# A change to a kernel

A Trainium2 kernel in Tile for eight cores. Each change is traced through the code before it is run; then its result is given, and at the end why.

## The inputs

The reference program's inputs, by name, type and shape, before any split over the cores:

~~~text
x: bfloat16 [32, 512, 64]
adj: bfloat16 [512, 512]
L0_gnn_weight_self: bfloat16 [64, 64]
L0_gnn_weight_neighbor: bfloat16 [64, 64]
L0_gnn_bias: bfloat16 [64]
L1_gnn_net_params: bfloat16 [8192]
L2_gnn_W: bfloat16 [64, 64]
L2_gnn_a: bfloat16 [128]
L3_gnn_Wh: bfloat16 [8, 64, 128]
L3_gnn_bh: bfloat16 [8, 128]
L3_gnn_W_out: bfloat16 [1024, 64]
L3_gnn_b_out: bfloat16 [64]
~~~

## The kernel

This version passes the check below.

~~~python
from concourse import mybir, bass
from concourse.masks import make_identity
F32 = mybir.dt.float32
BF = mybir.dt.bfloat16
F16 = mybir.dt.float16
AF = mybir.ActivationFunctionType
ALU = mybir.AluOpType
AX = mybir.AxisListType
P = 128
T = 4
N = 512
F = 64
H = 8
D = 128
NB = 4
BIG2 = -9000000000000000.0
BIG3 = -1e16
def input_shard_spec():
    return {"x": (("core_a", "core_b", "hbm"), None, None)}
def kernel(tc, ins, outs):
    nc = tc.nc
    V, S, G, PE = nc.vector, nc.scalar, nc.gpsimd, nc.tensor
    out = outs[0]
    with (
        tc.sbuf_pool(name="const", bufs=1) as cp,
        tc.sbuf_pool(name="state", bufs=1) as sp,
        tc.sbuf_pool(name="work", bufs=2) as wp,
        tc.sbuf_pool(name="small", bufs=4) as mp,
        tc.psum_pool(name="ps_s", bufs=3) as ps_s,
        tc.psum_pool(name="ps_t", bufs=2) as ps_t,
        tc.psum_pool(name="ps_a", bufs=2) as ps_a,
        tc.psum_pool(name="ps_o", bufs=1) as ps_o,
    ):
        S.preload_act_table_set("natural_log_exp_and_others")
        adjn = cp.tile([P, T, N], BF, name="adjn")
        nc.sync.dma_start(out=adjn[:], in_=ins["adj"][:, :].rearrange("(p t) m -> p t m", t=T))
        xin = cp.tile([P, NB, T, F], BF, name="xin")
        nc.scalar.dma_start(out=xin[:], in_=ins["x"][:, :, :].rearrange("b (p t) f -> p b t f", t=T))
        Wn = cp.tile([P, F], BF, name="Wn")
        Ws = cp.tile([P, F], BF, name="Ws")
        W1 = cp.tile([P, 2, F], BF, name="W1")
        npv = ins["L1_gnn_net_params"][:].rearrange("(l f g) -> f l g", l=2, f=F)
        W2 = cp.tile([F, 2, F], BF, name="W2")
        WhP = cp.tile([P, H // 2, D], BF, name="WhP")
        wv = ins["L3_gnn_Wh"][:, :, :].rearrange("(i two) c d -> two c i d", two=2)
        for h in range(2):
            sl = slice(h * F, (h + 1) * F)
            nc.sync.dma_start(out=Wn[sl, :], in_=ins["L0_gnn_weight_neighbor"][:, :])
            nc.sync.dma_start(out=Ws[sl, :], in_=ins["L0_gnn_weight_self"][:, :])
            nc.sync.dma_start(out=W1[sl, :, :], in_=npv)
            nc.sync.dma_start(out=WhP[sl, :, :], in_=wv[h])
            nc.scalar.dma_start(out=W2[:, h, :], in_=ins["L2_gnn_W"][:, :])
        b0 = cp.tile([1, 2, F], BF, name="b0")
        b0v = ins["L0_gnn_bias"][:].rearrange("(o f) -> o f", o=1)
        for h in range(2):
            nc.scalar.dma_start(out=b0[:, h, :], in_=b0v)
        a2 = cp.tile([F, 2], BF, name="a2")
        with nc.allow_non_contiguous_dma("small"):
            nc.scalar.dma_start(out=a2[:], in_=ins["L2_gnn_a"][:].rearrange("(k f) -> f k", k=2))
        bhn = cp.tile([H, D], BF, name="bhn")
        nc.scalar.dma_start(out=bhn[:], in_=ins["L3_gnn_bh"][:, :])
        Wout = cp.tile([P, H, F], BF, name="Wout")
        nc.scalar.dma_start(out=Wout[:], in_=ins["L3_gnn_W_out"][:, :].rearrange("(h d) f -> d h f", h=H))
        bout = cp.tile([P, F], BF, name="bout")
        nc.scalar.dma_start(out=bout[:], in_=ins["L3_gnn_b_out"][:].rearrange("(o f) -> o f", o=1).to_broadcast([P, F]))
        idf = cp.tile([P, P], F32, name="idf")
        make_identity(nc, idf[:])
        idb = cp.tile([P, P], BF, name="idb")
        V.tensor_copy(idb[:], idf[:])
        idh = cp.tile([P, P], F16, name="idh")
        V.tensor_copy(idh[:], idf[:])
        nid = cp.tile([P, P], BF, name="nid")
        V.tensor_scalar(nid[:], idf[:], BIG3, None, ALU.mult)
        ones = cp.tile([1, P], BF, name="ones")
        V.memset(ones[:], 1.0)
        eps = cp.tile([P, 1], F32, name="eps")
        V.memset(eps[:], 1e-5)
        def blockdiag(name, src, cols=F):
            t = cp.tile([P, 2, cols], BF, name=name)
            G.memset(t[:], 0.0)
            G.tensor_copy(t[0:F, 0, :], src[0:F, :])
            G.tensor_copy(t[F:P, 1, :], src[F:P, :])
            return t
        bWn = blockdiag("bWn", Wn)
        bWs = blockdiag("bWs", Ws)
        bW1 = [blockdiag("bW1%d" % i, W1[:, i, :]) for i in range(2)]
        adjp = cp.tile([P, T, N], BF, name="adjp")
        for t in range(T):
            V.tensor_copy(adjp[:, t, :].rearrange("p (j q) -> p j q", j=T),
                          adjn[:, t, :].rearrange("p (q j) -> p j q", j=T))
        adjT = cp.tile([P, T, N], BF, name="adjT")
        for j in range(T):
            pt = ps_t.tile([P, 2 * N], BF, name="pt")
            for t in range(T):
                PE.transpose(pt[:, t * P:(t + 1) * P], adjp[:, t, j * P:(j + 1) * P], idb[:])
            if j % 2:
                V.tensor_copy(adjT[:, j, :], pt[:, 0:N])
            else:
                S.copy(adjT[:, j, :], pt[:, 0:N])
        mask3 = cp.tile([P, T, N], F16, name="mask3")
        V.tensor_scalar(mask3[:], adjp[:], 0.0, None, ALU.is_equal)
        mask3b = cp.tile([P, T, N], BF, name="mask3b")
        V.tensor_copy(mask3b[:], mask3[:])
        adjm = cp.tile([P, T, N], BF, name="adjm")
        V.tensor_tensor(adjm[:], adjp[:], mask3b[:], ALU.add)
        mb2 = cp.tile([P, T, N], BF, name="mb2")
        V.tensor_scalar(mb2[:], adjp[:], 0.0, BIG2, ALU.is_le, ALU.mult)
        W2T = cp.tile([P, 2, F], BF, name="W2T")
        G.memset(W2T[:], 0.0)
        pt = ps_t.tile([P, 2 * N], BF, name="pt")
        PE.transpose(pt[:, 0:F], W2[:].rearrange("o k f -> o (k f)"), idb[0:F, 0:F])
        V.tensor_copy(W2T[0:F, 0, :], pt[0:F, 0:F])
        V.tensor_copy(W2T[F:P, 1, :], pt[F:P, 0:F])
        pa = ps_a.tile([P, N], F32, name="pa")
        PE.matmul(pa[:, 0:2], W2[:].rearrange("o k f -> o (k f)"), a2[:], start=True, stop=True)
        wa1 = cp.tile([P, 2], F16, name="wa1")
        V.memset(wa1[:], 0.0)
        V.tensor_copy(wa1[0:F, 0:1], pa[0:F, 0:1])
        V.tensor_copy(wa1[F:P, 1:2], pa[F:P, 0:1])
        wa2c = cp.tile([P, 1], F32, name="wa2c")
        V.tensor_copy(wa2c[:], pa[:, 1:2])
        wa2 = cp.tile([P, P], F16, name="wa2")
        V.tensor_copy(wa2[:], wa2c[:].to_broadcast([P, P]))
        bhT = cp.tile([P, H], F32, name="bhT")
        pt = ps_t.tile([P, 2 * N], BF, name="pt")
        PE.transpose(pt[:, 0:H], bhn[:], idb[0:H, 0:H])
        V.tensor_scalar(bhT[:], pt[:, 0:H], 0.99, None, ALU.mult)
        bhb = cp.tile([P, H], BF, name="bhb")
        V.tensor_copy(bhb[:], pt[:, 0:H])
        crow = cp.tile([1, F], BF, name="crow")
        pa = ps_a.tile([P, N], F32, name="pa")
        for h in range(H):
            PE.matmul(pa[0:1, 0:F], bhb[:, h:h + 1], Wout[:, h, :], start=(h == 0), stop=(h == H - 1))
        V.tensor_scalar(crow[:], pa[0:1, 0:F], 0.01, None, ALU.mult)
        M = cp.tile([P, H // 2, F], BF, name="M")
        A = cp.tile([F, H // 2, P], BF, name="A")
        for i in range(H // 2):
            pt = ps_t.tile([P, 2 * N], BF, name="pt")
            PE.transpose(pt[:, 0:P], WhP[:, i, :], idb[:])
            wt = wp.tile([P, P], BF, name="wt")
            V.tensor_copy(wt[:], pt[:, 0:P])
            pa = ps_a.tile([P, N], F32, name="pa")
            for h in range(2):
                sl = slice(h * F, (h + 1) * F)
                PE.matmul(pa[0:F, sl], wt[:, sl], wt[:, sl], start=True, stop=True)
            V.tensor_copy(A[:, i, :], pa[0:F, 0:P])
            pa = ps_a.tile([P, N], F32, name="pa")
            for h in range(2):
                sl = slice(h * F, (h + 1) * F)
                PE.matmul(pa[sl, 0:F], wt[:, sl], Wout[:, 2 * i + h, :], start=True, stop=True)
            V.tensor_scalar(M[:, i, :], pa[:, 0:F], 0.01, None, ALU.mult)
        rhs = [[cp.tile([P, 8, N], F16, name="rhs%d%d" % (k, e)) for e in range(2)] for k in range(2)]
        Z = [[cp.tile([P, N], BF, name="z%d%d" % (k, e)) for e in range(2)] for k in range(2)]
        for k in range(2):
            for e in range(2):
                dst = slice(F, P) if e == 0 else slice(0, F)
                rv = rhs[k][e][dst, :, :].rearrange("p (t o) n -> p t o n", o=2)
                for o in range(2):
                    nc.sync.dma_start(out=rv[:, :, o, :], in_=mask3[o * F:(o + 1) * F, :, :])
                lo = F if e == 0 else 0
                V.tensor_copy(Z[k][e][dst, :].rearrange("p (k n) -> p k n", n=F),
                              nid[dst, lo:lo + F].unsqueeze(1).to_broadcast([F, 8, F]))
        def layernorm(xv, hv, nb):
            g = nb * T
            s = mp.tile([P, g], F32, name="ln_s")
            V.tensor_reduce(s[:].rearrange("p (b t) -> p b t", t=T), xv, axis=AX.X, op=ALU.add)
            nm = mp.tile([P, g], F32, name="ln_m")
            V.tensor_scalar(nm[:], s[:], -1.0 / F, None, ALU.mult)
            c = wp.tile([P, g, F], F32, name="ln_c")
            cv = c[:].rearrange("p (b t) f -> p b t f", t=T)
            V.tensor_tensor(cv, xv, nm[:].rearrange("p (b t) -> p b t", t=T).unsqueeze(3).to_broadcast([P, nb, T, F]), ALU.add)
            sq = wp.tile([P, g, F], F32, name="ln_q")
            S.activation(sq[:], c[:], AF.Square)
            v = mp.tile([P, g], F32, name="ln_v")
            V.tensor_reduce(v[:], sq[:], axis=AX.X, op=ALU.add)
            lv = mp.tile([P, g], F32, name="ln_l")
            S.activation(lv[:], v[:], AF.Ln, bias=eps[:], scale=1.0 / F)
            r = mp.tile([P, g], F32, name="ln_r")
            S.activation(r[:], lv[:], AF.Exp, scale=-0.5)
            for b in range(nb):
                V.scalar_tensor_tensor(hv[:, b], c[:, b * T:(b + 1) * T, :], 0.0,
                                       r[:, b * T:(b + 1) * T].unsqueeze(2).to_broadcast([P, T, F]), ALU.max, ALU.mult)
        def transpose_pair(src, dst, idn, dt):
            pt = ps_t.tile([P, 2 * N], dt, name="pt")
            for t in range(T):
                PE.transpose(pt[:, t * P:(t + 1) * P], src[:, t, :], idn[:])
            V.tensor_copy(dst[:], pt[:, 0:N])
        def attend(p, rv):
            pts = wp.tile([P, T, T, P], F16, name="pts", bufs=2)
            for u in range(2):
                pt = ps_t.tile([P, 2 * N], F16, name="pt")
                for t in range(2):
                    for j in range(T):
                        PE.transpose(pt[:, (t * T + j) * P:(t * T + j + 1) * P], p[:, 2 * u + t, j * P:(j + 1) * P], idh[:])
                dv = pts[:, 2 * u:2 * u + 2, :, :].rearrange("p t j n -> p (t j n)")
                if u:
                    S.copy(dv, pt[:])
                else:
                    V.tensor_copy(dv, pt[:])
            po = ps_o.tile([P, T, F + 1], F32, name="po")
            for t in range(T):
                for j in range(T):
                    PE.matmul(po[:, t, :], pts[:, t, j, :], rv[:, j, :], start=(j == 0), stop=(j == T - 1))
            return po
        def normalise(po, dst):
            r = mp.tile([P, T], F32, name="rec")
            V.reciprocal(r[:], po[:, :, F])
            V.tensor_tensor(dst, po[:, :, 0:F], r[:].unsqueeze(2).to_broadcast([P, T, F]), ALU.mult)
        def adj_mul(h):
            pa = ps_a.tile([P, N], F32, name="pa")
            for j in range(T):
                PE.matmul(pa[:], h[:, j, :], adjT[:, j, :], start=(j == 0), stop=(j == T - 1))
            return pa
        def prologue(k):
            xv = xin[:, 2 * k:2 * k + 2]
            h = wp.tile([P, T, 2, F], F16, name="h")
            layernorm(xv, h[:].rearrange("p t b f -> p b t f"), 2)
            h2d = h[:].rearrange("p t b f -> p t (b f)")
            hT = wp.tile([P, N], F16, name="hT")
            transpose_pair(h2d, hT, idh, F16)
            pa = adj_mul(h2d)
            ts = wp.tile([P, N], F16, name="ts")
            S.copy(ts[:], pa[:])
            po = ps_a.tile([P, T, 2, F], F32, name="pa")
            for t in range(T):
                o = po[:, t].rearrange("p b f -> p (b f)")
                PE.matmul(o, hT[:, t * P:(t + 1) * P], bWs[:].rearrange("p b f -> p (b f)"), start=True, stop=False)
                PE.matmul(o, ts[:, t * P:(t + 1) * P], bWn[:].rearrange("p b f -> p (b f)"), start=False, stop=False)
                PE.matmul(o, ones[:], b0[:].rearrange("p b f -> p (b f)"), start=False, stop=True)
            x1 = sp.tile([P, 2, T, F], F32, name="x1_%d" % k)
            V.tensor_tensor(x1[:], xv, po[:].rearrange("p t b f -> p b t f"), ALU.add)
            h = wp.tile([P, T, 2, F], F16, name="h")
            layernorm(x1[:], h[:].rearrange("p t b f -> p b t f"), 2)
            pa = adj_mul(h[:].rearrange("p t b f -> p t (b f)"))
            ts = wp.tile([P, N], F16, name="ts")
            S.copy(ts[:], pa[:])
            po = ps_a.tile([P, T, 2, F], F32, name="pa")
            for t in range(T):
                PE.matmul(po[:, t].rearrange("p b f -> p (b f)"), ts[:, t * P:(t + 1) * P],
                          bW1[0][:].rearrange("p b f -> p (b f)"), start=True, stop=True)
            z = wp.tile([P, T, P], BF, name="z")
            S.activation(z[:], po[:].rearrange("p t b f -> p t (b f)"), AF.Relu)
            pa = adj_mul(z)
            tz = wp.tile([P, N], BF, name="tz")
            S.copy(tz[:], pa[:])
            po = ps_a.tile([P, T, 2, F], F32, name="pa")
            for t in range(T):
                PE.matmul(po[:, t].rearrange("p b f -> p (b f)"), tz[:, t * P:(t + 1) * P],
                          bW1[1][:].rearrange("p b f -> p (b f)"), start=True, stop=True)
            x2 = sp.tile([P, 2, T, F], F32, name="x2_%d" % k)
            for b in range(2):
                V.scalar_tensor_tensor(x2[:, b], po[:, :, b, :], 0.0, x1[:, b], ALU.max, ALU.add)
            h = wp.tile([P, T, 2, F], F16, name="h")
            layernorm(x2[:], h[:].rearrange("p t b f -> p b t f"), 2)
            hT = wp.tile([P, N], F16, name="hT")
            transpose_pair(h[:].rearrange("p t b f -> p t (b f)"), hT, idh, F16)
            po = ps_a.tile([P, T, 2, F], F32, name="pa")
            for t in range(T):
                PE.matmul(po[:, t].rearrange("p b f -> p (b f)"), hT[:, t * P:(t + 1) * P],
                          W2T[:].rearrange("p b f -> p (b f)"), start=True, stop=True)
            wh = wp.tile([P, 2, T, F + 1], F16, name="wh")
            G.memset(wh[:, :, :, F:F + 1], 1.0)
            S.copy(wh[:, :, :, 0:F].rearrange("p b t f -> p t b f"), po[:])
            pe1 = ps_a.tile([P, T, 2], F32, name="pa")
            for t in range(T):
                PE.matmul(pe1[:, t, :], hT[:, t * P:(t + 1) * P], wa1[:], start=True, stop=True)
            e1 = mp.tile([P, 2, T], F32, name="e1")
            V.tensor_copy(e1[:].rearrange("p b t -> p t b"), pe1[:])
            x3 = sp.tile([P, 2, T, F], F32, name="x3_%d" % k)
            for b in range(2):
                sl = slice(b * F, (b + 1) * F)
                pb = ps_a.tile([P, N], F32, name="pa")
                PE.matmul(pb[:], wa2[sl, :], hT[sl, :], start=True, stop=True)
                mx = mp.tile([P, T], F32, name="mx2")
                lg = [wp.tile([P, N], F32, name="sc", bufs=10) for t in range(T)]
                for t in range(T):
                    V.tensor_tensor_reduce(lg[t][:], pb[:], mb2[:, t, :], 1.0, -3.0e38, ALU.add, ALU.max, mx[:, t:t + 1])
                m1 = mp.tile([P, T], F32, name="m1")
                V.tensor_tensor(m1[:], mx[:], e1[:, b], ALU.add)
                m2 = mp.tile([P, T], F32, name="m2")
                V.scalar_tensor_tensor(m2[:], m1[:], 0.2, m1[:], ALU.mult, ALU.max)
                nm = mp.tile([P, T], F32, name="nm2")
                V.tensor_scalar(nm[:], m2[:], -1.0, None, ALU.mult)
                c1 = mp.tile([P, T], F32, name="c1")
                V.tensor_tensor(c1[:], e1[:, b], nm[:], ALU.add)
                c2 = mp.tile([P, T], F32, name="c2")
                V.scalar_tensor_tensor(c2[:], e1[:, b], 0.2, nm[:], ALU.mult, ALU.add)
                p = wp.tile([P, T, N], F16, name="p")
                pb2 = wp.tile([P, T, N], F16, name="p2", bufs=1)
                for t in range(T):
                    S.activation(p[:, t, :], lg[t][:], AF.Exp, bias=c1[:, t:t + 1])
                    S.activation(pb2[:, t, :], lg[t][:], AF.Exp, bias=c2[:, t:t + 1], scale=0.2)
                    V.tensor_tensor(p[:, t, :], p[:, t, :], pb2[:, t, :], ALU.max)
                o = attend(p, wh[:, b])
                hp = wp.tile([P, T, F], F32, name="hp")
                normalise(o, hp[:])
                mn = wp.tile([P, T, F], F32, name="mn")
                G.tensor_scalar(mn[:], hp[:], 0.0, None, ALU.min)
                S.activation(mn[:], mn[:], AF.Exp)
                V.scalar_tensor_tensor(x3[:, b], hp[:], 0.0, x2[:, b], ALU.max, ALU.add)
                V.scalar_tensor_tensor(x3[:, b], mn[:], -1.0, x3[:, b], ALU.add, ALU.add)
            return x3
        def softmax_rows(ps_tiles, p):
            mx = mp.tile([P, T], F32, name="mx")
            sc = [wp.tile([P, N], F32, name="sc", bufs=10) for t in range(T)]
            for t in range(T):
                V.tensor_tensor_reduce(sc[t][:], ps_tiles(t)[:], adjm[:, t, :], 1.0, -3.0e38, ALU.mult, ALU.max, mx[:, t:t + 1])
            nm = mp.tile([P, T], F32, name="nm")
            G.tensor_scalar(nm[:], mx[:], -1.0, None, ALU.mult)
            for t in range(T):
                S.activation(p[:, t, :], sc[t][:], AF.Exp, bias=nm[:, t:t + 1])
        def layer3(bi, x3):
            k = bi % 2
            h = wp.tile([P, T, F + 1], F16, name="h3")
            G.memset(h[:, :, F:F + 1], 1.0)
            layernorm(x3.unsqueeze(1), h[:, :, 0:F].unsqueeze(1), 1)
            hh = wp.tile([P, T, 2, F], F16, name="hh")
            G.tensor_copy(hh[:], h[:, :, 0:F].unsqueeze(2).to_broadcast([P, T, 2, F]))
            hT = wp.tile([P, N], F16, name="hT3")
            transpose_pair(hh[:].rearrange("p t b f -> p t (b f)"), hT, idh, F16)
            R = rhs[k]
            for e in range(2):
                sl = slice(e * F, (e + 1) * F)
                nc.sync.dma_start(out=R[e][sl, :, :], in_=hT[sl, :].unsqueeze(1).to_broadcast([F, 8, N]))
            cat = wp.tile([P, H, N], BF, name="cat")
            oTs = [wp.tile([P, N], F16, name="oT", bufs=8) for i in range(H // 2)]
            for i in range(H // 2):
                zz = Z[i % 2]
                pa = ps_a.tile([P, N], F32, name="pa")
                PE.matmul(pa[:], A[:, i, :], hT[0:F, :], start=True, stop=True)
                S.copy(zz[0][0:F, :], pa[0:F, :])
                V.tensor_copy(zz[1][F:P, :], pa[F:P, :])
                on = wp.tile([P, T, 2, F], F16, name="on")
                for e in range(2):
                    def scores(t, e=e):
                        pq = ps_s.tile([P, N], F32, name="pq")
                        for o in range(2):
                            blk = 2 * t + o
                            PE.matmul(pq[o * F:(o + 1) * F, :], zz[e][:, blk * F:(blk + 1) * F], R[e][:, blk, :], start=True, stop=True)
                        return pq
                    p = wp.tile([P, T, N], F16, name="p")
                    softmax_rows(scores, p)
                    po = attend(p, h)
                    normalise(po, on[:, :, e, :])
                oT = oTs[i]
                transpose_pair(on[:].rearrange("p t b f -> p t (b f)"), oT, idh, F16)
                for e in range(2):
                    sl = slice(e * F, (e + 1) * F)
                    pa = ps_a.tile([P, N], F32, name="pa")
                    PE.matmul(pa[:], WhP[sl, i, :], oT[sl, :], start=True, stop=True)
                    hd = 2 * i + e
                    S.activation(cat[:, hd, :], pa[:], AF.Relu, bias=bhT[:, hd:hd + 1], scale=0.99)
            ph = ps_a.tile([P, T, F], F32, name="pa")
            for t in range(T):
                tl = slice(t * P, (t + 1) * P)
                PE.matmul(ph[:, t, :], ones[:], crow[:], start=True, stop=False)
                for i in range(H // 2):
                    PE.matmul(ph[:, t, :], oTs[i][:, tl], M[:, i, :], start=False, stop=False)
                for hd in range(H):
                    PE.matmul(ph[:, t, :], cat[:, hd, tl], Wout[:, hd, :], start=False, stop=(hd == H - 1))
            hl = wp.tile([P, T, 3, F], BF, name="hl")
            V.tensor_copy(hl[:, :, 0, :], ph[:])
            V.tensor_tensor(hl[:, :, 1, :], ph[:], hl[:, :, 0, :], ALU.subtract)
            G.tensor_copy(hl[:, :, 2, :], hl[:, :, 0, :])
            hv = wp.tile([P, T, F + 1], BF, name="hv")
            G.memset(hv[:, :, F:F + 1], 1.0)
            G.tensor_copy(hv[:, :, 0:F], hl[:, :, 0, :])
            t1 = wp.tile([P, N], BF, name="t1")
            transpose_pair(hl[:, :, 0:2, :].rearrange("p t b f -> p t (b f)"), t1, idb, BF)
            t2 = wp.tile([P, N], BF, name="t2")
            transpose_pair(hl[:, :, 1:3, :].rearrange("p t b f -> p t (b f)"), t2, idb, BF)
            def scores2(t):
                pq = ps_s.tile([P, N], F32, name="pq")
                tl = slice(t * P, (t + 1) * P)
                PE.matmul(pq[:], nid[:], mask3b[:, t, :], start=True, stop=False)
                PE.matmul(pq[:], t1[0:F, tl], t1[0:F, :], start=False, stop=False)
                PE.matmul(pq[:], t1[:, tl], t2[:], start=False, stop=True)
                return pq
            p = wp.tile([P, T, N], F16, name="p")
            softmax_rows(scores2, p)
            po = attend(p, hv)
            y = wp.tile([P, T, F], F32, name="y")
            normalise(po, y[:])
            V.tensor_tensor(y[:], y[:], bout[:].unsqueeze(1).to_broadcast([P, T, F]), ALU.add)
            yl = wp.tile([P, T, F], F32, name="yl")
            V.scalar_tensor_tensor(yl[:], y[:], 0.01, y[:], ALU.mult, ALU.max)
            ob = wp.tile([P, T * F], BF, name="ob")
            V.tensor_tensor(ob[:].rearrange("p (t f) -> p t f", t=T), yl[:], x3, ALU.add)
            return ob
        ov = out[:, :, :].rearrange("(r b) (p t) f -> b p r (t f)", b=NB, t=T)
        for k in range(2):
            x3 = prologue(k)
            for b in range(2):
                ob = layer3(2 * k + b, x3[:, b])
                ev = wp.tile([P, 8, T * F], BF, name="ev")
                with tc.collective(replica_groups=[list(range(8))], shared_outs=[ev[:]], sems=1) as cc:
                    (recv,) = cc.sems
                    inc = cc.remote_dma_broadcast_einops(ev[:], ob[:], remote_sem=recv, repeat="R p f -> S p R f")
                    cc.wait_inc(recv, 16, acquire=[ev[:]])
                nc.sync.dma_start(out=ov[2 * k + b], in_=ev[:])
~~~

## The check

Each version is built for the chip and then run in the instruction-level simulator with its race detector on. The run must end, and the outputs must be finite and agree with the reference within bounds. A version can fail by a data race, a semaphore race, a deadlock, NaN or inf, wrong values, a read of memory that it has not written, or a refusal by the build. The simulator fills memory that was never written with NaN and refuses most reads of bytes that still belong to an earlier tile. Tile gives a tile its slot at its first write; tiles of one tag take their slots in the order in which the code first writes them, while other ready work may be reordered; a deadlock over slots is found when the kernel is built.

## Change 1, to the kernel above

~~~diff
--- before.py
+++ after.py
@@ -26,13 +26,12 @@
         tc.sbuf_pool(name="state", bufs=1) as sp,
         tc.sbuf_pool(name="work", bufs=2) as wp,
         tc.sbuf_pool(name="small", bufs=4) as mp,
-        tc.psum_pool(name="ps_s", bufs=3) as ps_s,
-        tc.psum_pool(name="ps_t", bufs=2) as ps_t,
+        tc.psum_pool(name="ps_s", bufs=5) as ps_s,
         tc.psum_pool(name="ps_a", bufs=2) as ps_a,
         tc.psum_pool(name="ps_o", bufs=1) as ps_o,
     ):
         S.preload_act_table_set("natural_log_exp_and_others")
-        adjn = cp.tile([P, T, N], BF, name="adjn")
+        adjn = wp.tile([P, T, N], BF, name="pts", bufs=3)
         nc.sync.dma_start(out=adjn[:], in_=ins["adj"][:, :].rearrange("(p t) m -> p t m", t=T))
         xin = cp.tile([P, NB, T, F], BF, name="xin")
         nc.scalar.dma_start(out=xin[:], in_=ins["x"][:, :, :].rearrange("b (p t) f -> p b t f", t=T))
@@ -90,14 +89,14 @@
                           adjn[:, t, :].rearrange("p (q j) -> p j q", j=T))
         adjT = cp.tile([P, T, N], BF, name="adjT")
         for j in range(T):
-            pt = ps_t.tile([P, 2 * N], BF, name="pt")
+            pt = ps_a.tile([P, 2 * N], BF, name="pa")
             for t in range(T):
                 PE.transpose(pt[:, t * P:(t + 1) * P], adjp[:, t, j * P:(j + 1) * P], idb[:])
             if j % 2:
                 V.tensor_copy(adjT[:, j, :], pt[:, 0:N])
             else:
                 S.copy(adjT[:, j, :], pt[:, 0:N])
-        mask3 = cp.tile([P, T, N], F16, name="mask3")
+        mask3 = wp.tile([P, T, N], F16, name="p", bufs=3)
         V.tensor_scalar(mask3[:], adjp[:], 0.0, None, ALU.is_equal)
         mask3b = cp.tile([P, T, N], BF, name="mask3b")
         V.tensor_copy(mask3b[:], mask3[:])
@@ -107,7 +106,7 @@
         V.tensor_scalar(mb2[:], adjp[:], 0.0, BIG2, ALU.is_le, ALU.mult)
         W2T = cp.tile([P, 2, F], BF, name="W2T")
         G.memset(W2T[:], 0.0)
-        pt = ps_t.tile([P, 2 * N], BF, name="pt")
+        pt = ps_a.tile([P, 2 * N], BF, name="pa")
         PE.transpose(pt[:, 0:F], W2[:].rearrange("o k f -> o (k f)"), idb[0:F, 0:F])
         V.tensor_copy(W2T[0:F, 0, :], pt[0:F, 0:F])
         V.tensor_copy(W2T[F:P, 1, :], pt[F:P, 0:F])
@@ -122,7 +121,7 @@
         wa2 = cp.tile([P, P], F16, name="wa2")
         V.tensor_copy(wa2[:], wa2c[:].to_broadcast([P, P]))
         bhT = cp.tile([P, H], F32, name="bhT")
-        pt = ps_t.tile([P, 2 * N], BF, name="pt")
+        pt = ps_a.tile([P, 2 * N], BF, name="pa")
         PE.transpose(pt[:, 0:H], bhn[:], idb[0:H, 0:H])
         V.tensor_scalar(bhT[:], pt[:, 0:H], 0.99, None, ALU.mult)
         bhb = cp.tile([P, H], BF, name="bhb")
@@ -135,7 +134,7 @@
         M = cp.tile([P, H // 2, F], BF, name="M")
         A = cp.tile([F, H // 2, P], BF, name="A")
         for i in range(H // 2):
-            pt = ps_t.tile([P, 2 * N], BF, name="pt")
+            pt = ps_a.tile([P, 2 * N], BF, name="pa")
             PE.transpose(pt[:, 0:P], WhP[:, i, :], idb[:])
             wt = wp.tile([P, P], BF, name="wt")
             V.tensor_copy(wt[:], pt[:, 0:P])
@@ -181,26 +180,31 @@
                 V.scalar_tensor_tensor(hv[:, b], c[:, b * T:(b + 1) * T, :], 0.0,
                                        r[:, b * T:(b + 1) * T].unsqueeze(2).to_broadcast([P, T, F]), ALU.max, ALU.mult)
         def transpose_pair(src, dst, idn, dt):
-            pt = ps_t.tile([P, 2 * N], dt, name="pt")
+            pt = ps_a.tile([P, 2 * N], dt, name="pa")
             for t in range(T):
                 PE.transpose(pt[:, t * P:(t + 1) * P], src[:, t, :], idn[:])
             V.tensor_copy(dst[:], pt[:, 0:N])
-        def attend(p, rv):
-            pts = wp.tile([P, T, T, P], F16, name="pts", bufs=2)
+        def transpose_p(p, dma):
+            pts = wp.tile([P, T * T, P], F16, name="pts", bufs=3)
+            if dma:
+                nc.sync.dma_start_transpose(out=pts[:], in_=p[:].rearrange("p t m -> p (t m)"))
+                return pts
             for u in range(2):
-                pt = ps_t.tile([P, 2 * N], F16, name="pt")
-                for t in range(2):
-                    for j in range(T):
-                        PE.transpose(pt[:, (t * T + j) * P:(t * T + j + 1) * P], p[:, 2 * u + t, j * P:(j + 1) * P], idh[:])
-                dv = pts[:, 2 * u:2 * u + 2, :, :].rearrange("p t j n -> p (t j n)")
+                pt = ps_s.tile([P, 2 * N], F16, name="pq")
+                for c in range(8):
+                    t, j = 2 * u + c // T, c % T
+                    PE.transpose(pt[:, c * P:(c + 1) * P], p[:, t, j * P:(j + 1) * P], idh[:])
+                dv = pts[:, 8 * u:8 * u + 8, :].rearrange("p c n -> p (c n)")
                 if u:
                     S.copy(dv, pt[:])
                 else:
                     V.tensor_copy(dv, pt[:])
+            return pts
+        def attend(pts, rv):
             po = ps_o.tile([P, T, F + 1], F32, name="po")
             for t in range(T):
                 for j in range(T):
-                    PE.matmul(po[:, t, :], pts[:, t, j, :], rv[:, j, :], start=(j == 0), stop=(j == T - 1))
+                    PE.matmul(po[:, t, :], pts[:, t * T + j, :], rv[:, j, :], start=(j == 0), stop=(j == T - 1))
             return po
         def normalise(po, dst):
             r = mp.tile([P, T], F32, name="rec")
@@ -267,89 +271,106 @@
             e1 = mp.tile([P, 2, T], F32, name="e1")
             V.tensor_copy(e1[:].rearrange("p b t -> p t b"), pe1[:])
             x3 = sp.tile([P, 2, T, F], F32, name="x3_%d" % k)
-            for b in range(2):
-                sl = slice(b * F, (b + 1) * F)
-                pb = ps_a.tile([P, N], F32, name="pa")
-                PE.matmul(pb[:], wa2[sl, :], hT[sl, :], start=True, stop=True)
-                mx = mp.tile([P, T], F32, name="mx2")
-                lg = [wp.tile([P, N], F32, name="sc", bufs=10) for t in range(T)]
-                for t in range(T):
-                    V.tensor_tensor_reduce(lg[t][:], pb[:], mb2[:, t, :], 1.0, -3.0e38, ALU.add, ALU.max, mx[:, t:t + 1])
-                m1 = mp.tile([P, T], F32, name="m1")
-                V.tensor_tensor(m1[:], mx[:], e1[:, b], ALU.add)
-                m2 = mp.tile([P, T], F32, name="m2")
-                V.scalar_tensor_tensor(m2[:], m1[:], 0.2, m1[:], ALU.mult, ALU.max)
-                nm = mp.tile([P, T], F32, name="nm2")
-                V.tensor_scalar(nm[:], m2[:], -1.0, None, ALU.mult)
-                c1 = mp.tile([P, T], F32, name="c1")
-                V.tensor_tensor(c1[:], e1[:, b], nm[:], ALU.add)
-                c2 = mp.tile([P, T], F32, name="c2")
-                V.scalar_tensor_tensor(c2[:], e1[:, b], 0.2, nm[:], ALU.mult, ALU.add)
-                p = wp.tile([P, T, N], F16, name="p")
-                pb2 = wp.tile([P, T, N], F16, name="p2", bufs=1)
-                for t in range(T):
-                    S.activation(p[:, t, :], lg[t][:], AF.Exp, bias=c1[:, t:t + 1])
-                    S.activation(pb2[:, t, :], lg[t][:], AF.Exp, bias=c2[:, t:t + 1], scale=0.2)
-                    V.tensor_tensor(p[:, t, :], p[:, t, :], pb2[:, t, :], ALU.max)
-                o = attend(p, wh[:, b])
-                hp = wp.tile([P, T, F], F32, name="hp")
-                normalise(o, hp[:])
-                mn = wp.tile([P, T, F], F32, name="mn")
-                G.tensor_scalar(mn[:], hp[:], 0.0, None, ALU.min)
-                S.activation(mn[:], mn[:], AF.Exp)
-                V.scalar_tensor_tensor(x3[:, b], hp[:], 0.0, x2[:, b], ALU.max, ALU.add)
-                V.scalar_tensor_tensor(x3[:, b], mn[:], -1.0, x3[:, b], ALU.add, ALU.add)
-            return x3
-        def softmax_rows(ps_tiles, p):
-            mx = mp.tile([P, T], F32, name="mx")
-            sc = [wp.tile([P, N], F32, name="sc", bufs=10) for t in range(T)]
-            for t in range(T):
-                V.tensor_tensor_reduce(sc[t][:], ps_tiles(t)[:], adjm[:, t, :], 1.0, -3.0e38, ALU.mult, ALU.max, mx[:, t:t + 1])
-            nm = mp.tile([P, T], F32, name="nm")
-            G.tensor_scalar(nm[:], mx[:], -1.0, None, ALU.mult)
-            for t in range(T):
-                S.activation(p[:, t, :], sc[t][:], AF.Exp, bias=nm[:, t:t + 1])
-        def layer3(bi, x3):
-            k = bi % 2
-            h = wp.tile([P, T, F + 1], F16, name="h3")
+            return x2, hT, wh, e1, x3
+        def l2_front(st, b, dma):
+            x2, hT, wh, e1, x3 = st
+            sl = slice(b * F, (b + 1) * F)
+            pb = ps_a.tile([P, N], F32, name="pa")
+            PE.matmul(pb[:], wa2[sl, :], hT[sl, :], start=True, stop=True)
+            mx = mp.tile([P, T], F32, name="mx2")
+            lg = [wp.tile([P, N], F32, name="lg", bufs=5) for t in range(T)]
+            for t in range(T):
+                V.tensor_tensor_reduce(lg[t][:], pb[:], mb2[:, t, :], 1.0, -3.0e38, ALU.add, ALU.max, mx[:, t:t + 1])
+            m1 = mp.tile([P, T], F32, name="m1")
+            V.tensor_tensor(m1[:], mx[:], e1[:, b], ALU.add)
+            m2 = mp.tile([P, T], F32, name="m2")
+            V.scalar_tensor_tensor(m2[:], m1[:], 0.2, m1[:], ALU.mult, ALU.max)
+            c1 = mp.tile([P, T], F32, name="c1")
+            V.tensor_tensor(c1[:], e1[:, b], m2[:], ALU.subtract)
+            c2 = mp.tile([P, T], F32, name="c2")
+            V.scalar_tensor_tensor(c2[:], e1[:, b], 0.2, m2[:], ALU.mult, ALU.subtract)
+            p = wp.tile([P, T, N], F16, name="p", bufs=3)
+            pb2 = wp.tile([P, T, N], F16, name="p2", bufs=1)
+            for t in range(T):
+                S.activation(p[:, t, :], lg[t][:], AF.Exp, bias=c1[:, t:t + 1])
+                S.activation(pb2[:, t, :], lg[t][:], AF.Exp, bias=c2[:, t:t + 1], scale=0.2)
+                V.tensor_tensor(p[:, t, :], p[:, t, :], pb2[:, t, :], ALU.max)
+            return transpose_p(p, dma)
+        def l2_back(st, b, pts):
+            x2, hT, wh, e1, x3 = st
+            o = attend(pts, wh[:, b])
+            hp = wp.tile([P, T, F], F32, name="hp")
+            normalise(o, hp[:])
+            mn = wp.tile([P, T, F], F32, name="mn")
+            G.tensor_scalar(mn[:], hp[:], 0.0, None, ALU.min)
+            S.activation(mn[:], mn[:], AF.Exp)
+            V.scalar_tensor_tensor(x3[:, b], hp[:], 0.0, x2[:, b], ALU.max, ALU.add)
+            V.scalar_tensor_tensor(x3[:, b], mn[:], -1.0, x3[:, b], ALU.add, ALU.add)
+        def softmax_rows(ps_tile, p):
+            for t in range(T):
+                pq = ps_tile(t)
+                mx = mp.tile([P, 1], F32, name="mx", bufs=8)
+                V.tensor_tensor_reduce(pq[:], pq[:], adjm[:, t, :], 1.0, -3.0e38, ALU.mult, ALU.max, mx[:])
+                nm = mp.tile([P, 1], F32, name="nm", bufs=8)
+                G.tensor_scalar(nm[:], mx[:], -1.0, None, ALU.mult)
+                S.activation(p[:, t, :], pq[:], AF.Exp, bias=nm[:])
+        class Batch:
+            pass
+        def l3_start(bi, x3):
+            B = Batch()
+            B.bi, B.x3 = bi, x3
+            h = wp.tile([P, T, F + 1], F16, name="h3", bufs=3)
             G.memset(h[:, :, F:F + 1], 1.0)
             layernorm(x3.unsqueeze(1), h[:, :, 0:F].unsqueeze(1), 1)
             hh = wp.tile([P, T, 2, F], F16, name="hh")
             G.tensor_copy(hh[:], h[:, :, 0:F].unsqueeze(2).to_broadcast([P, T, 2, F]))
             hT = wp.tile([P, N], F16, name="hT3")
             transpose_pair(hh[:].rearrange("p t b f -> p t (b f)"), hT, idh, F16)
-            R = rhs[k]
+            B.R = rhs[bi % 2]
             for e in range(2):
                 sl = slice(e * F, (e + 1) * F)
-                nc.sync.dma_start(out=R[e][sl, :, :], in_=hT[sl, :].unsqueeze(1).to_broadcast([F, 8, N]))
-            cat = wp.tile([P, H, N], BF, name="cat")
-            oTs = [wp.tile([P, N], F16, name="oT", bufs=8) for i in range(H // 2)]
-            for i in range(H // 2):
-                zz = Z[i % 2]
-                pa = ps_a.tile([P, N], F32, name="pa")
-                PE.matmul(pa[:], A[:, i, :], hT[0:F, :], start=True, stop=True)
-                S.copy(zz[0][0:F, :], pa[0:F, :])
-                V.tensor_copy(zz[1][F:P, :], pa[F:P, :])
-                on = wp.tile([P, T, 2, F], F16, name="on")
-                for e in range(2):
-                    def scores(t, e=e):
-                        pq = ps_s.tile([P, N], F32, name="pq")
-                        for o in range(2):
-                            blk = 2 * t + o
-                            PE.matmul(pq[o * F:(o + 1) * F, :], zz[e][:, blk * F:(blk + 1) * F], R[e][:, blk, :], start=True, stop=True)
-                        return pq
-                    p = wp.tile([P, T, N], F16, name="p")
-                    softmax_rows(scores, p)
-                    po = attend(p, h)
-                    normalise(po, on[:, :, e, :])
-                oT = oTs[i]
-                transpose_pair(on[:].rearrange("p t b f -> p t (b f)"), oT, idh, F16)
+                nc.sync.dma_start(out=B.R[e][sl, :, :], in_=hT[sl, :].unsqueeze(1).to_broadcast([F, 8, N]))
+            B.h, B.hT = h, hT
+            B.cat = wp.tile([P, H, N], BF, name="cat")
+            B.oT = [wp.tile([P, N], F16, name="oT", bufs=8) for i in range(H // 2)]
+            B.on = {}
+            return B
+        def l3_q(B, i):
+            zz = Z[i % 2]
+            pa = ps_a.tile([P, N], F32, name="pa")
+            PE.matmul(pa[:], A[:, i, :], B.hT[0:F, :], start=True, stop=True)
+            zs = wp.tile([P, N], BF, name="zs")
+            S.copy(zs[:], pa[:])
+            G.tensor_copy(zz[0][0:F, :], zs[0:F, :])
+            G.tensor_copy(zz[1][F:P, :], zs[F:P, :])
+        def head_front(B, hd, dma):
+            i, e = hd // 2, hd % 2
+            zz = Z[i % 2]
+            def scores(t):
+                pq = ps_s.tile([P, N], F32, name="pq")
+                for o in range(2):
+                    blk = 2 * t + o
+                    PE.matmul(pq[o * F:(o + 1) * F, :], zz[e][:, blk * F:(blk + 1) * F], B.R[e][:, blk, :], start=True, stop=True)
+                return pq
+            p = wp.tile([P, T, N], F16, name="p", bufs=3)
+            softmax_rows(scores, p)
+            return transpose_p(p, dma)
+        def head_back(B, hd, pts):
+            i, e = hd // 2, hd % 2
+            po = attend(pts, B.h)
+            if e == 0:
+                B.on[i] = wp.tile([P, T, 2, F], F16, name="on")
+            normalise(po, B.on[i][:, :, e, :])
+            if e == 1:
+                transpose_pair(B.on[i][:].rearrange("p t b f -> p t (b f)"), B.oT[i], idh, F16)
                 for e in range(2):
                     sl = slice(e * F, (e + 1) * F)
                     pa = ps_a.tile([P, N], F32, name="pa")
-                    PE.matmul(pa[:], WhP[sl, i, :], oT[sl, :], start=True, stop=True)
-                    hd = 2 * i + e
-                    S.activation(cat[:, hd, :], pa[:], AF.Relu, bias=bhT[:, hd:hd + 1], scale=0.99)
+                    PE.matmul(pa[:], WhP[sl, i, :], B.oT[i][sl, :], start=True, stop=True)
+                    h2 = 2 * i + e
+                    S.activation(B.cat[:, h2, :], pa[:], AF.Relu, bias=bhT[:, h2:h2 + 1], scale=0.99)
+        def out_front(B, dma):
+            cat, oTs = B.cat, B.oT
             ph = ps_a.tile([P, T, F], F32, name="pa")
             for t in range(T):
                 tl = slice(t * P, (t + 1) * P)
@@ -365,6 +386,7 @@
             hv = wp.tile([P, T, F + 1], BF, name="hv")
             G.memset(hv[:, :, F:F + 1], 1.0)
             G.tensor_copy(hv[:, :, 0:F], hl[:, :, 0, :])
+            B.hv = hv
             t1 = wp.tile([P, N], BF, name="t1")
             transpose_pair(hl[:, :, 0:2, :].rearrange("p t b f -> p t (b f)"), t1, idb, BF)
             t2 = wp.tile([P, N], BF, name="t2")
@@ -376,25 +398,68 @@
                 PE.matmul(pq[:], t1[0:F, tl], t1[0:F, :], start=False, stop=False)
                 PE.matmul(pq[:], t1[:, tl], t2[:], start=False, stop=True)
                 return pq
-            p = wp.tile([P, T, N], F16, name="p")
+            p = wp.tile([P, T, N], F16, name="p", bufs=3)
             softmax_rows(scores2, p)
-            po = attend(p, hv)
+            return transpose_p(p, dma)
+        def out_back(B, pts, ob):
+            po = attend(pts, B.hv)
             y = wp.tile([P, T, F], F32, name="y")
             normalise(po, y[:])
-            V.tensor_tensor(y[:], y[:], bout[:].unsqueeze(1).to_broadcast([P, T, F]), ALU.add)
+            G.tensor_tensor(y[:], y[:], bout[:].unsqueeze(1).to_broadcast([P, T, F]), ALU.add)
             yl = wp.tile([P, T, F], F32, name="yl")
             V.scalar_tensor_tensor(yl[:], y[:], 0.01, y[:], ALU.mult, ALU.max)
-            ob = wp.tile([P, T * F], BF, name="ob")
-            V.tensor_tensor(ob[:].rearrange("p (t f) -> p t f", t=T), yl[:], x3, ALU.add)
-            return ob
-        ov = out[:, :, :].rearrange("(r b) (p t) f -> b p r (t f)", b=NB, t=T)
-        for k in range(2):
-            x3 = prologue(k)
-            for b in range(2):
-                ob = layer3(2 * k + b, x3[:, b])
-                ev = wp.tile([P, 8, T * F], BF, name="ev")
-                with tc.collective(replica_groups=[list(range(8))], shared_outs=[ev[:]], sems=1) as cc:
-                    (recv,) = cc.sems
-                    inc = cc.remote_dma_broadcast_einops(ev[:], ob[:], remote_sem=recv, repeat="R p f -> S p R f")
-                    cc.wait_inc(recv, 16, acquire=[ev[:]])
-                nc.sync.dma_start(out=ov[2 * k + b], in_=ev[:])
+            V.tensor_tensor(ob.rearrange("p (t f) -> p t f", t=T), yl[:], B.x3, ALU.add)
+        obs = [sp.tile([P, NB - 1, T * F], BF, name="ob0"), sp.tile([P, 1, T * F], BF, name="ob1")]
+        ov = out[:, :, :].rearrange("(r b) (p t) f -> p r b (t f)", b=NB, t=T)
+        def exchange(ob, b0, nb):
+            ev = sp.tile([P, 8, nb * T * F], BF, name="ev%d" % b0)
+            with tc.collective(replica_groups=[list(range(8))], shared_outs=[ev[:]], sems=1) as cc:
+                (recv,) = cc.sems
+                cc.remote_dma_broadcast_einops(ev[:], ob[:].rearrange("p b f -> p (b f)"), remote_sem=recv, repeat="R p f -> S p R f")
+                cc.wait_inc(recv, 16, acquire=[ev[:]])
+            for b in range(nb):
+                nc.sync.dma_start(out=ov[:, :, b0 + b, :], in_=ev[:, :, b * T * F:(b + 1) * T * F])
+        pending = []
+        def step(front, back):
+            r = front()
+            while pending:
+                pending.pop(0)()
+            pending.append(lambda: back(r))
+        def flush():
+            while pending:
+                pending.pop(0)()
+        st = {0: prologue(0)}
+        Bs = {}
+        def l2_unit(b, dma):
+            s_ = st[b // 2]
+            step(lambda: l2_front(s_, b % 2, dma), lambda r: l2_back(s_, b % 2, r))
+        def out_unit(b, dma):
+            ob = obs[b // (NB - 1)][:, b % (NB - 1), :]
+            step(lambda: out_front(Bs[b], dma), lambda r: out_back(Bs[b], r, ob))
+        l2_unit(0, True)
+        l2_unit(1, True)
+        flush()
+        for b in range(NB):
+            dma = b < NB - 1
+            if b not in Bs:
+                Bs[b] = l3_start(b, st[b // 2][4][:, b % 2])
+                l3_q(Bs[b], 0)
+            for hd in range(H):
+                if hd % 2 == 0 and hd < H - 2:
+                    l3_q(Bs[b], hd // 2 + 1)
+                if hd == 6 and b < NB - 1:
+                    Bs[b + 1] = l3_start(b + 1, st[(b + 1) // 2][4][:, (b + 1) % 2])
+                    l3_q(Bs[b + 1], 0)
+                step(lambda: head_front(Bs[b], hd, dma), lambda r, B=Bs[b], hd=hd: head_back(B, hd, r))
+                if hd == 2 and b > 0:
+                    out_unit(b - 1, True)
+                if b == 0 and hd == 2:
+                    st[1] = prologue(1)
+                if b == 0 and hd in (4, 5):
+                    l2_unit(hd - 2, True)
+                if b == NB - 1 and hd == 4:
+                    exchange(obs[0], 0, NB - 1)
+        flush()
+        out_unit(NB - 1, False)
+        flush()
+        exchange(obs[1], NB - 1, 1)
~~~

### Trace

1. Hunks in order.
 - Pools: `ps_t` goes; `ps_s` grows from 3 to 5.
 - `adjn` moves to work tag "pts" with three slots. `mask3` moves to tag "p" with three slots.
 - All `pt` tiles in setup and in `transpose_pair` become tag "pa" of `ps_a`.
 - `attend` splits into `transpose_p` (DMA transpose, or PE through "pq") and a matmul part.
 - Layer 2 splits into `l2_front` and `l2_back`, with tag "lg" at 5 and the sign of `nm` folded into subtracts.
 - `softmax_rows` works in place in PSUM, with per-row `mx` and `nm`.
 - Layer 3 splits into `l3_start`, `l3_q`, `head_front`, `head_back`, `out_front` and `out_back`. Z is filled by GpSimd through `zs`.
 - Outputs gather in `obs`. Two exchanges replace four. `step` runs each back one unit behind its front.

2. PSUM space. "pq" is 5 banks, "pa" 2 and "po" 1, which makes 8. A 2-byte `[P, 2 * N]` tile is 2048 bytes, one bank. `po` in `attend` is 4*65*4 = 1040 bytes. The eight banks per partition are filled exactly.

3. SBUF. Const loses 8 KiB, and "pts" and "p" gain 4 KiB each. "sc" loses 20 KiB and "lg" adds 10. `ev0` is 12 KiB and `ev3` 4 KiB, against 8 KiB before. `zs` adds 2 KiB, and `obs` and "h3" about 1.5 KiB net. Growth is about 2 KiB.

4. Could `adjn` or `mask3` lose its slot while still read? `adjn` is read only by the `adjp` copies. `mask3` is read by `mask3b` and by the `rv` DMAs. Both have three slots, and the fourth tile of a tag waits for the release, which depends on every accessor. The first `p` comes from `l2_front(0)`, so the three `p` slots hold `mask3` and two `p` tiles. Nothing that frees `mask3` depends on a later `p`.

5. Does any code hold two "pa" tiles while asking for a third? In setup, `pt` for `bhT` is read by `bhb` and then free; `crow` takes the next. In the M loop, `pt` is read into `wt`, then come two `pa`, each evacuated before the next is needed. In the prologue, `po` goes to `wh` and `pe1` goes to `e1`. In `out_front`, `ph` is read by the two `hl` operations before the `t1` transpose. Each tile's readers need no later "pa" tile, so the chain always drains.

6. In-place softmax: `V.tensor_tensor_reduce(pq[:], pq[:], adjm[:, t, :], ...)`. One input is PSUM and the other SBUF, so the one-PSUM-input limit on VectorE holds. The output is fp32, which the PSUM page of the Trainium skill allows. Input and output have the same addresses and order, so no element is overwritten before it is read. ScalarE then reads `pq` with `bias=nm[:]`. `nm` comes from GpSimd reading `mx`, both in SBUF. The next matmuls into that bank have `start=True`, so stale bits or VectorE data do not add. `mx` and `nm` have 8 slots of one column, and a row frees its own.

7. Scores: two matmuls write `pq[0:64]` and `pq[64:128]`. These are different quadrants, so the second start does not clear the first's bits. This is unchanged.

8. DMA transpose: `out=pts[:]` is [128, 16, 128] and the input is [128, 2048] fp16. For chunk c = t*4+j the matmul needs `pts[q, c, n] = p[n, t, j*128+q]`. A blockwise transpose with the chunk on the middle dim gives that, and the PE branch writes the same layout: u=1, c=5 gives t=3, j=1, slot 13 = 3*4+1. The dtype is 2 bytes, the destination is SBUF, the partitions are 128 and the issuer is SP, which the DMA page requires. The builder call's own chunk order is not printed. All transposes are issued from one queue, so no two streams meet.

9. `l2_front` algebra: formerly c2 = 0.2*e1 + (-m2), now `ALU.mult, ALU.subtract` with `m2`, which is equal. c1 likewise. "lg": the first front takes slots 0-3, the second takes 4 and then waits for the first's activations, which need `c1` and `c2`. These need all four maxima of their own front only, and 4 is below 5.

10. Z hazards. At hd=0, `l3_q(B, 1)` writes Z[1]. At hd=2, `l3_q(B, 2)` writes Z[0] after the fronts of heads 0 and 1. At hd=4, Z[1] follows heads 2 and 3. At hd=6, `l3_q(Bs[b + 1], 0)` writes Z[0] after heads 4 and 5, and heads 6 and 7 use Z[1]. The next batch's hd=0 rewrites Z[1] after head 7. The program order is right and Tile tracks these accesses. `zs[F:P]` to `zz[1][F:P]` keeps partitions and stays in SBUF, so GpSimd may do it. The masks in the other halves stay untouched.

11. `rhs[bi % 2]`: batch b+1 starts at hd=6 of b and writes the other set, last read by b-1. The mask halves are not overwritten: `R[e][sl]` is 0:64 for e=0, and the mask is in 64:128.

12. Does a back run too late? Batch 0: units l2 0 and 1, then `flush()`, so x3[:,0] and x3[:,1] exist. hd 2 traces `prologue(1)`; hd 4 and 5 queue l2 units 2 and 3. Unit 3's back pops in the hd 6 step, long before `l3_start(2)` in batch 1. Batch b's head 7 back pops at hd 0 of b+1, and `out_unit(b)` comes after hd 2, so `cat` and all `oT` are written. In batch 3, `out_unit(2)`'s back pops in the hd 3 step, and `exchange(obs[0])` follows hd 4. All three rows of `obs[0]` are written by then.

13. Closures: `front` runs at once; the head back binds `B=Bs[b], hd=hd`. The l2 and out lambdas capture function locals. `obs[b // 3][:, b % 3, :]` gives rows 0, 1, 2, then `ob1` row 0.

14. Slots over the pipeline. "pts": front n+1 writes before back n reads, so two are live out of three. "oT" has 8, four per batch; batch b+1's are created at hd 6 but first written in backs of b+1. "cat": batch 2's first write is after `out_unit(0)`. "h3" has three: the new batch's, the current one's and one spare. "hT": prologue 1's two tiles reuse slots whose readers, `l2_front` 0 and 1, are earlier. "wh" has one per prologue. "on": e=0 and e=1 of one i are consecutive backs of heads, and two slots suffice.

15. Exchange. `ev` is [128, 8, 768], then [128, 8, 256]; the source flattens to [128, 768]. `ov[:, :, b0 + b, :]` is [128, 8, 256], matching `ev[:, :, b*256:(b+1)*256]`. `acquire` orders the stores after the wait on 16. Each collective has its own `sems=1`.

16. Could transposes meet remote writes? The skill's hang page names that as a DMA hang. Batch 3 has `dma = b < NB - 1` false, and the last transpose, `out_unit(2, True)`, feeds `obs[0]` itself. Tile serialises transposes against remote sends. A peer's write needs this core's ready signal, whose place is in unseen builder code.

17. Weighing. No certain fault was found. The riskiest new access is the DMA transpose into `pts` beside the mid-stream exchange. It is closed by `dma = b < NB - 1` and by `out_unit(b - 1, True)` preceding `exchange(obs[0], 0, NB - 1)`. The in-place PSUM softmax closes by `start=True`. The residual doubt is the transpose call's layout and the builder's treatment of the collective. The forecast is a pass.

Verdict before the run: it passes the check (chance of passing: 77 in 100).

### Result

The version passed the check.

## Why change 1 passed

A near version read memory that it had not written, or went out of bounds:

~~~text
concourse.bass_interp.WorkerFailure: Worker process crashed during simulation: 1 (exit code 1), 2 (exit code 1), 3 (exit code 1), 4 (exit code 1), 5 (exit code 1), 6 (exit code 1), 7 (exit code 1), 8 (exit code 1)
Worker 1 raised RuntimeError: Attempt to read data for sbuf tensor oT_2628 (id: 544) accessed memory that's potentially conflicting with
- oT_1260 (line 335, id: 286)
(The other workers' errors are in this exception's `raised`, and on stderr.)
~~~

From that version to this one:

~~~diff
--- before.py
+++ after.py
@@ -460,4 +460,5 @@
                 if b == NB - 1 and hd == 4:
                     exchange(obs[0], 0, NB - 1)
+        flush()
         out_unit(NB - 1, False)
         flush()
~~~

`step` calls `r = front()` before it empties `pending`, so each back runs one unit late. Most backs can wait, but `out_front` reads what every head's back produces, the last one's included: `oTs[i][:, tl]` for all four `i`, and all eight heads of `cat`.

For batches 0 to 2, head 7's back is popped in the next batch's hd 0 step, and `out_unit(b - 1, True)` comes only after hd 2. Batch 3 has no next batch. Head 7's back is still in `pending` when the loop ends, and only the `flush()` ahead of `out_unit(NB - 1, False)` runs it first.

The near version lacks exactly that line. There `out_front` for batch 3 is traced before `transpose_pair(..., B.oT[i], idh, F16)` for i = 3, so the matmul reads a tile that nothing has written. The message names a read of `oT_2628` that conflicts with `oT_1260`. The first is likely `oT[3]` of batch 3, and the second an earlier batch's tile, likely batch 1's with eight slots and four tiles per batch. Heads 6 and 7 of `cat` would be unwritten too (not run).

The rule, from the code and the message: Tile orders accesses as the code issues them, so a reader traced before its writer gets no wait for it.

The trace in hindsight. The forecast was right, but its named riskiest place, the DMA transpose beside the exchange, is not the one the near run shows. Step 12 came closest: it asked "Does a back run too late?" and closed batches 0 to 2, but its "pops at hd 0 of b+1" has no b+1 for batch 3, and the `flush()` after the loop was left untraced.

Step 14 is false in part: "prologue 1's two tiles reuse slots whose readers, `l2_front` 0 and 1, are earlier". Only the second `hT` tile has those readers; the first is read by prologue 0's `bWs` matmuls.

The pass settles, for the simulator only, step 8's unprinted chunk order. Step 16 rested partly on unseen builder code for the ready signal; nothing about the chip follows.

To carry over. When a loop is pipelined so that each back runs after the next front, check the last trip separately: a following front that reads the last back's output needs the queue emptied first.
